# A change to a kernel

A Trainium2 kernel in raw Bass. Each change is traced through the code before it is run; then its result is given, and at the end why.

## The inputs

The reference program's inputs, by name, type and shape:

~~~text
x: float32 [8, 128, 512]
ctx_4096: float32 [8, 128, 512]
pos_BxS2: int32 [8, 128]
mask_BxSxS2_bk0: bool [8, 128, 128]
mask_Bx1x4096_ff1: float32 [8, 1, 512]
mask_BxSxS2_ik0: int32 [8, 128, 128]
L0_xattn_position_bias: float32 [32, 128, 128]
L0_xattn_ln_weight: float32 [512]
L0_xattn_w_q: float32 [4096, 512]
L0_xattn_w_k: float32 [4096, 512]
L0_xattn_w_v: float32 [4096, 512]
L0_xattn_w_out: float32 [512, 4096]
L0_ffn_W_base: float32 [512, 512]
L0_ffn_b_base: float32 [512]
L0_ffn_W_router: float32 [8, 512]
L0_ffn_b_router: float32 [8]
L0_ffn_lora_A: float32 [8, 512, 16]
L0_ffn_lora_B: float32 [8, 16, 512]
L1_xattn_Wq: float32 [64, 128]
L1_xattn_bq: float32 [64]
L1_xattn_Wk: float32 [64, 128]
L1_xattn_bk: float32 [64]
L1_xattn_Wv: float32 [64, 128]
L1_xattn_bv: float32 [64]
L1_xattn_Wo: float32 [128, 64]
L1_xattn_bo: float32 [128]
L1_ffn_weight: int8 [512, 512]
L1_ffn_weight_scales: float16 [512]
L1_ffn_bias: float16 [1, 512]
L2_xattn_Wq: float32 [512, 4096]
L2_xattn_Wk: float32 [512, 1024]
L2_xattn_Wv: float32 [512, 1024]
L2_xattn_Wo: float32 [4096, 512]
L2_ffn_w1: float32 [1376, 512]
L2_ffn_w2: float32 [1376, 512]
L2_ffn_w3: float32 [512, 1376]
L3_xattn_Wq: float32 [512, 4096]
L3_xattn_Wk: float32 [512, 1024]
L3_xattn_Wv: float32 [512, 1024]
L3_xattn_Wo: float32 [4096, 512]
L3_xattn_q_norm_w: float32 [128]
L3_xattn_k_norm_w: float32 [128]
L3_ffn_A_w: float32 [512, 512]
L3_ffn_B_w: float32 [512, 512]
L3_ffn_Wq_w: float32 [16, 512]
L3_ffn_keys: float32 [64, 16]
~~~

## The kernel

This version passes the check below. Parts that the changes do not touch are left out, as marked.

~~~python
import math
from contextlib import ExitStack
import numpy as np
import concourse.bass as bass
from concourse import mybir
F32 = mybir.dt.float32
F32R = mybir.dt.float32r
BF16 = mybir.dt.bfloat16
F16 = mybir.dt.float16
I32 = mybir.dt.int32
I8 = mybir.dt.int8
U8 = mybir.dt.uint8
# ... lines 13 to 19 left out
NT = NB * P
BANK = 512
H = 32
# ... lines 23 to 32 left out
class Steps:
    def __init__(self, engine, sem, base=0):
        self.engine, self.sem, self.base, self.n = engine, sem, base, 0
    def mark(self, ins):
        ins.then_inc(self.sem, 1)
        self.n += 1
    def wait(self):
        self.engine.wait_ge(self.sem, self.base + self.n)
class Stage:
    def __init__(self, nc, name):
        self.nc, self.name, self.ctx, self.sems = nc, name, ExitStack(), []
    def sem(self, name):
        s = self.nc.alloc_semaphore(name=f"{self.name}_{name}")
        self.sems.append(s)
        return s
# ... lines 48 to 59 left out
class Norm:
    def __init__(self, st, space):
# ... lines 62 to 64 left out
        self.var, self.rstd, self.half = space[:, 8, :], space[:, 9, :], space[:, 10, :]
        self.var_ready, self.rstd_ready = st.sem("var_ready"), st.sem("rstd_ready")
        self.half_set = st.sem("half_set")
# ... lines 68 to 84 left out
class TransposedNorm:
    def __init__(self, nc, st, x, ident, h_t, banks, space, h, lnw_in=None, h2=None, sq=None):
        self.nc, self.x, self.ident, self.h_t, self.lnw_in, self.h, self.h2, self.sq = nc, x, ident, h_t, lnw_in, h, h2, sq
        self.tp = [bank.rearrange("p (c n) -> p c n", c=DC) for bank in banks]
        self.norm = Norm(st, space)
        self.rms = lnw_in is not None
        self.src = h2 if self.rms else h
        self.h_ready, self.tp_ready, self.hi_done, self.lo_done, self.own = (
            st.sem(n) for n in ("h_ready", "tp_ready", "hi_done", "lo_done", "norm_own"))
        if self.rms:
            self.ssq, self.ms, self.r2, self.lnw = (space[:, (i + 11) * NB:(i + 11) * NB + n]
                                                    for i, n in enumerate((NB, NB, NB, DC)))
            self.lnw_loaded, self.ssq_ready, self.ms_ready, self.r2_ready, self.ln_ready = (
                st.sem(n) for n in ("lnw_loaded", "ssq_ready", "rms_ready", "r2_ready", "ln_ready"))
# ... lines 99 to 142 left out
    def on_tensor(self, pe):
        for b in range(NB):
# ... lines 145 to 147 left out
            for c in range(DC):
                ins = self.nc.tensor.transpose(self.tp[b % 4][:, c, :], self.src[:, b, c * P:(c + 1) * P], self.ident[:, :])
            ins.then_inc(self.tp_ready, 1)
        pe.wait_ge(self.lo_done, NB)
    def on_scalar(self, act):
# ... lines 153 to 161 left out
        for b in range(NB):
# ... lines 163 to 165 left out
            if self.rms:
                for c in range(DC):
                    ins = nc.scalar.activation(dst[:, c, :], tile[:, c, :], ACT.Copy, scale=self.lnw[:, c:c + 1])
            else:
                ins = nc.scalar.activation(dst, tile, ACT.Copy)
# ... lines 171 to 179 left out
class Rounding:
    SCALE = 2.0 ** 60
    def __init__(self, nc, st, at, flat_in, rounded, first, sizes):
# ... lines 183 to 190 left out
        cols = blocks * NF4_BLOCK
        self.w = at("nf_w", [P, 2, cols])
        self.t = at("nf_t", [P, NF4_RING, cols], BF16)
        self.acc = at("nf_acc", [P, 2, cols])
# ... lines 195 to 197 left out
        self.loaded = [st.sem("nf_loaded0"), st.sem("nf_loaded1")]
        self.stored = [st.sem("nf_stored0"), st.sem("nf_stored1")]
        self.shifts_set, self.own, self.v_ready, self.t_ready, self.t_used, self.done = (
            st.sem(n) for n in ("nf_shifts_set", "nf_own", "nf_v_ready", "nf_t_ready", "nf_t_used", "nf_done"))
# ... lines 202 to 215 left out
    def on_scalar(self, act, count):
        for unit in range(self.act_at, min(self.act_at + count, len(self.sizes) * NF4_UNITS)):
# ... lines 218 to 232 left out
            cols = slice(0, self.width(p))
            self.nc.scalar.activation(self.t[:, m % NF4_RING, cols], self.w[:, p % 2, cols], ACT.Identity,
                                      bias=self.shifts[:, u - 2:u - 1], scale=self.SCALE).then_inc(self.t_ready, 1)
        self.act_at += count
    def on_vector(self, dve, count):
        nc = self.nc
        for unit in range(self.dve_at, min(self.dve_at + count, len(self.sizes) * NF4_UNITS)):
            p, u = unit // NF4_UNITS, unit % NF4_UNITS
            cols, blocks = slice(0, self.width(p)), self.sizes[p]
            w, acc = self.w[:, p % 2, cols], self.acc[:, p % 2, cols]
# ... lines 243 to 264 left out
            else:
# ... lines 266 to 268 left out
                c, t = self.terms[i][1], self.t[:, m % NF4_RING, cols]
# ... lines 270 to 312 left out
def bias_attention_stage(nc, x, ident, ctx_t, h_t, free_at, x_in, ident_in, ctxt_in, pieces_in, mask_in, bias_in, lnw_in,
                         nf4):
    st = Stage(nc, "a0")
    KB = 1024
# ... lines 317 to 351 left out
    raw_loaded = [st.sem(f"raw_loaded{n}") for n in range(4)]
    ctx_loaded = [st.sem(f"ctx_loaded{n}") for n in range(DC)]
    bias_loaded = [st.sem("bias_loaded0"), st.sem("bias_loaded1")]
    (x_loaded, ident_loaded, lnw_loaded, mask_loaded, ctx_hi, ctx_lo, split_own, split_done, a_ready, kept, added, bias_ready,
     neg_set, s_ready, s_used, shift_ready, exp_done, inv_ready, norm_done, t_ready, pt_done, o_ready, o_hi, o_taken, own,
     own_norm, ln_ready, ssq_ready, ms_ready, r2_ready, h_ready, hp_ready, h_hi, h_lo) = (st.sem(n) for n in (
         "x_loaded ident_loaded lnw_loaded mask_loaded ctx_hi ctx_lo split_own split_done a_ready kept added bias_ready "
         "neg_set s_ready s_used shift_ready exp_done inv_ready norm_done t_ready pt_done o_ready o_hi o_taken own "
         "own_norm ln_ready ssq_ready ms_ready r2_ready h_ready hp_ready h_hi h_lo").split())
    weights, tiles = bias_weights(), bias_tiles()
    split_count = counted(weights)
    made_count = counted(tiles)
    kept_count = counted([key for key in tiles if key[0] != "o"])
    added_count = counted([key for key in tiles if key[0] == "o"])
    def bank(key):
        return pa[:, (made_count[key] - 1) % BIAS_RING, :]
    with nc.Block() as block:
# ... lines 369 to 390 left out
        def _(pool):
            def split(key):
                n = split_count[key] - 1
                kind, i = key
                src = raw[:, n % 4, :]
                if kind in "kq":
                    dst = wqk[:, "qk".index(kind)]
                    if i > 0:
                        pool.wait_ge(a_ready, made_count[kind, i - 1, 1])
                elif kind == "v":
                    dst = wv[:, :, :, i % 4, :]
                    if i >= 4:
                        pool.wait_ge(a_ready, made_count["v", i // 4 - 1, NB - 1])
                else:
                    dst = wo[:, i % 2]
                    pool.wait_ge(a_ready, made_count["o", i // 2 - 1, NB - 1] if i >= 2 else made_count["q", 0, 0])
                if kind != "o":
                    src = src.rearrange("p (c n) -> p c n", c=DC)
                pool.wait_ge(raw_loaded[n % 4], 16 * (n // 4 + 1))
                nc.gpsimd.tensor_scalar(dst[:, HI], src, 1.0, 0.0, ALU.mult, ALU.add).then_inc(split_own, 1)
                pool.wait_ge(split_own, n + 1)
                nc.gpsimd.tensor_tensor(dst[:, LO], src, dst[:, HI].bitcast(F32), ALU.subtract).then_inc(split_done, 1)
# ... lines 413 to 464 left out
        def _(pe):
            def tile_of(key):
                n = made_count[key] - 1
# ... lines 468 to 473 left out
                return bank(key)
# ... lines 475 to 482 left out
            def turn(kind, n):
                src = h_t if kind == "q" else ctx_t
                pe.wait_ge(split_done, split_count[kind, n])
                for half in range(2):
                    out = tile_of((kind, n, half))
                    for c in range(DC):
                        ins = mm3(nc, out, lambda p: wqk[:, "qk".index(kind), p, c, :],
                                  lambda p: src[:, p, c, half * BANK:(half + 1) * BANK], c == 0, c == DC - 1)
                    ins.then_inc(a_ready, 1)
            def transpose_h(b):
                pe.wait_ge(h_ready, b + 1)
                if b >= 4:
                    pe.wait_ge(h_lo, b - 3)
# ... lines 496 to 498 left out
            def scores(head, t):
# ... lines 500 to 502 left out
                for i in range(4):
                    cols = slice((4 * t + i) * P, (4 * t + i + 1) * P)
                    ins = nc.tensor.matmul(pscore[:, t, i * P:(i + 1) * P], qt[:, cols], kt[:, cols], start=True, stop=True)
# ... lines 506 to 513 left out
            def weigh(head, t):
                pe.wait_ge(pt_done, 2 * head + t + 1)
                cols = slice(head % 4 * P, (head % 4 + 1) * P)
                for i in range(4):
                    ins = nc.tensor.matmul(ptv[:, t, i * P:(i + 1) * P], v[:, head // 4 % 2, 4 * t + i, cols],
# ... lines 519 to 532 left out
            pe.wait_ge(h_lo, NB)
# ... lines 534 to 562 left out
        def _(act):
            def keep(key):
                kind, n, i = key
                dst = v[:, n % 2, i, :] if kind == "v" else (qt if kind == "q" else kt)[:, i * BANK:(i + 1) * BANK]
                act.wait_ge(a_ready, made_count[key])
                nc.scalar.activation(dst, bank(key), ACT.Copy).then_inc(kept, 1)
# ... lines 569 to 574 left out
            for c in range(DC):
                act.wait_ge(ctx_loaded[c], 16)
                nc.scalar.activation(ctx_t[:, HI, c, :], ctx_raw[:, c, :], ACT.Copy).then_inc(ctx_hi, 1)
# ... lines 578 to 591 left out
            for b in range(NB):
                act.wait_ge(hp_ready, b + 1)
                nc.scalar.activation(h_t[:, HI, :, b * P:(b + 1) * P], ph[b % 4], ACT.Copy).then_inc(h_hi, 1)
# ... lines 595 to 602 left out
            for h in range(H):
                for t in range(2):
                    act.wait_ge(t_ready, 2 * h + t + 1)
                    nc.scalar.activation(pt[:, t, :], ptv[:, t, :], ACT.Copy).then_inc(pt_done, 1)
# ... lines 607 to 612 left out
                if h % 2 == 0 and h > 0:
                    act.wait_ge(a_ready, made_count["o", h // 2 - 1, NB - 1])
                for t in range(2):
                    act.wait_ge(o_ready, 2 * h + t + 1)
                    nc.scalar.activation(ot[:, h % 2, HI, t * BANK:(t + 1) * BANK], ptv[:, t, :], ACT.Copy).then_inc(o_hi, 1)
# ... lines 618 to 627 left out
        def _(dve):
            steps = Steps(dve, own)
            def rest_of_h(b):
                dve.wait_ge(h_hi, b + 1)
                dst = h_t[:, :, :, b * P:(b + 1) * P]
                nc.vector.tensor_tensor(dst[:, LO], ph[b % 4], dst[:, HI].bitcast(F32), ALU.subtract).then_inc(h_lo, 1)
# ... lines 634 to 650 left out
            def rest_of_o(head, t):
                dve.wait_ge(o_hi, 2 * head + t + 1)
                cols = slice(t * BANK, (t + 1) * BANK)
                nc.vector.tensor_tensor(ot[:, head % 2, LO, cols], ptv[:, t, :], ot[:, head % 2, HI, cols].bitcast(F32),
                                        ALU.subtract).then_inc(o_taken, 1)
            def add_output(n, b):
                key = ("o", n, b)
                dve.wait_ge(a_ready, made_count[key])
                if n > 0:
                    dve.wait_ge(added, added_count["o", n - 1, b])
                nc.vector.tensor_tensor(x[:, b, :], bank(key), x[:, b, :], ALU.add).then_inc(added, 1)
# ... lines 662 to 666 left out
            norm.stats_on_vector(nc, Steps(dve, own_norm), x)
# ... lines 668 to 740 left out
def latent_attention_stage(nc, x, ident, ctx_t, h_t, free_at, pieces_in, kq_norm_in):
    st = Stage(nc, "a3")
    KB = 1024
# ... lines 744 to 764 left out
    top, shift, total, inv, qms, qsc, half = (next_at(n, [P, NB]) for n in (
        "top", "shift", "total", "inv", "qms", "qsc", "half"))
# ... lines 767 to 774 left out
    raw_loaded = [st.sem(f"raw_loaded{n}") for n in range(4)]
    (kqw_loaded, const_set, kw_ready, split_own, split_done, a_ready, kv_copied, kept, q_hi, kt_hi, taken, squared, ss_ready, qsc_ready,
     ks_own, ks_ready, krs_ready, kn_ready, s_ready, shift_ready, exp_done, inv_ready, norm_done, t_ready, pt_done,
     o_ready, o_hi, o_taken, own, own_norm, h_ready, hp_ready, h_hi, h_lo) = (st.sem(n) for n in (
         "kqw_loaded const_set kw_ready split_own split_done a_ready kv_copied kept q_hi kt_hi taken squared ss_ready qsc_ready "
         "ks_own ks_ready krs_ready kn_ready s_ready shift_ready exp_done inv_ready norm_done t_ready pt_done "
         "o_ready o_hi o_taken own own_norm h_ready hp_ready h_hi h_lo").split())
    weights, tiles = latent_weights(), latent_tiles()
    split_count = counted(weights)
    made_count = counted(tiles)
# ... lines 785 to 788 left out
    def bank(key):
        return pa[:, (made_count[key] - 1) % LATENT_RING, :]
    def blocks(part, i):
        return 4 * (part % 2) + 2 * i, part // 2
    with nc.Block() as block:
# ... lines 794 to 803 left out
        def _(pool):
            def split(key):
                n = split_count[key] - 1
                kind, i = key
                src = raw[:, n % 4, :]
                if kind == "q":
                    dst = wq
                    if i > 0:
                        pool.wait_ge(a_ready, made_count["q", i - 1, 1])
                elif kind in "kv":
                    dst = wkv[:, :, :, "kv".index(kind), :]
                    if i > 0:
                        pool.wait_ge(a_ready, made_count["kv", i - 1, 3, 1])
                else:
                    dst = wo[:, i % 2]
                    if i >= 2:
                        pool.wait_ge(a_ready, made_count["o", i // 2 - 1, NB - 1])
                if kind != "o":
                    src = src.rearrange("p (c n) -> p c n", c=DC)
                pool.wait_ge(raw_loaded[n % 4], 16 * (n // 4 + 1))
                nc.gpsimd.tensor_scalar(dst[:, HI], src, 1.0, 0.0, ALU.mult, ALU.add).then_inc(split_own, 1)
                pool.wait_ge(split_own, n + 1)
                nc.gpsimd.tensor_tensor(dst[:, LO], src, dst[:, HI].bitcast(F32), ALU.subtract).then_inc(split_done, 1)
# ... lines 827 to 876 left out
        def _(pe):
            def tile_of(key):
                n = made_count[key] - 1
# ... lines 880 to 885 left out
                return bank(key)
            def keys_and_values(n, part, i):
# ... lines 888 to 890 left out
                src = (ctx_t, h_t)[s]
                pe.wait_ge(split_done, split_count["v", n])
                for m in range(2):
                    b = first + m
                    for c in range(DC):
                        ins = mm3(nc, out[:, m * 2 * P:(m + 1) * 2 * P], lambda p: src[:, p, c, b * P:(b + 1) * P],
# ... lines 897 to 918 left out
            def transpose_h(b):
                pe.wait_ge(h_ready, b + 1)
                if b >= 4:
                    pe.wait_ge(h_lo, b - 3)
# ... lines 923 to 966 left out
            pe.wait_ge(h_lo, NB)
# ... lines 968 to 1023 left out
        def _(act):
            def copy_keys(n, part, i):
                key, m = ("kv", n, part, i), 4 * n + part
                act.wait_ge(a_ready, made_count[key])
                src = bank(key).rearrange("p (b w n) -> p b w n", b=2, w=2)
                if kept_count[key] >= 3:
                    act.wait_ge(ks_own, kept_count[key] - 2)
                nc.scalar.activation(k2[:, i, :, :], src[:, :, 0, :], ACT.Square)
                nc.scalar.activation(kn[:, m % 2, 2 * i:2 * i + 2, :], src[:, :, 0, :], ACT.Copy).then_inc(kv_copied, 1)
            def keep_values(n, part, i):
                first, s = blocks(part, i)
                key = ("kv", n, part, i)
                src = bank(key).rearrange("p (b w n) -> p b w n", b=2, w=2)
                nc.scalar.activation(v[:, n % 2, first:first + 2, s, :], src[:, :, 1, :], ACT.Copy).then_inc(kept, 1)
            def queries_hi(head, half):
                key, cols = ("q", head, half), slice(half * BANK, (half + 1) * BANK)
                act.wait_ge(a_ready, made_count[key])
                nc.scalar.activation(q2[:, cols], bank(key), ACT.Square).then_inc(squared, 1)
                nc.scalar.activation(qt[:, HI, cols], bank(key), ACT.Copy).then_inc(q_hi, 1)
            def keys_hi(n, part):
                first, s = blocks(part, 0)
                key = ("kt", n, part)
                act.wait_ge(a_ready, made_count[key])
                nc.scalar.activation(kt[:, n % 2, HI, first:first + 4, s, :], bank(key).rearrange("p (b n) -> p b n", b=4),
                                     ACT.Copy, scale=kw[:, :]).then_inc(kt_hi, 1)
# ... lines 1049 to 1055 left out
            def copy_weights(head, t):
                act.wait_ge(t_ready, 4 * head + t + 1)
                nc.scalar.activation(pt[:, t, :], ptv[:, t % 2, :], ACT.Copy).then_inc(pt_done, 1)
# ... lines 1059 to 1065 left out
            for b in range(NB):
                act.wait_ge(hp_ready, b + 1)
                nc.scalar.activation(h_t[:, HI, :, b * P:(b + 1) * P], ph[b % 4], ACT.Copy).then_inc(h_hi, 1)
            keys_hi(0, 0)
            for part in range(2, 4):
                act.wait_ge(a_ready, made_count["kt", 0, part - 2])
# ... lines 1072 to 1085 left out
            for h in range(H):
# ... lines 1087 to 1104 left out
                if h % 2 == 0 and h > 0:
                    act.wait_ge(a_ready, made_count["o", h // 2 - 1, NB - 1])
                for t in range(2):
                    act.wait_ge(o_ready, 2 * h + t + 1)
                    nc.scalar.activation(ot[:, h % 2, HI, t * BANK:(t + 1) * BANK], ptv[:, t, :], ACT.Copy).then_inc(o_hi, 1)
# ... lines 1110 to 1114 left out
        def _(dve):
            steps, key_steps = Steps(dve, own), Steps(dve, ks_own)
            def rest_of_h(b):
                dve.wait_ge(h_hi, b + 1)
                dst = h_t[:, :, :, b * P:(b + 1) * P]
                nc.vector.tensor_tensor(dst[:, LO], ph[b % 4], dst[:, HI].bitcast(F32), ALU.subtract).then_inc(h_lo, 1)
# ... lines 1121 to 1133 left out
            def rest_of_keys(n, part):
# ... lines 1135 to 1138 left out
                nc.vector.scalar_tensor_tensor(dst[:, LO], bank(key).rearrange("p (b n) -> p b n", b=4), kw[:, :],
                                               dst[:, HI].bitcast(F32), ALU.mult, ALU.subtract).then_inc(taken, 1)
            def rest_of_queries(head, half):
                key, cols = ("q", head, half), slice(half * BANK, (half + 1) * BANK)
                dve.wait_ge(q_hi, q_count[key])
                nc.vector.tensor_tensor(qt[:, LO, cols], bank(key), qt[:, HI, cols].bitcast(F32), ALU.subtract
                                        ).then_inc(taken, 1)
            def mean_squares(head):
                key = ("ss", head)
                dve.wait_ge(a_ready, made_count[key])
                nc.vector.tensor_scalar(qms[:, :], bank(key)[:, 0:NB], P * 1e-6, None, ALU.add).then_inc(ss_ready, 1)
# ... lines 1150 to 1163 left out
            def rest_of_o(head, t):
                dve.wait_ge(o_hi, 2 * head + t + 1)
                cols = slice(t * BANK, (t + 1) * BANK)
                nc.vector.tensor_tensor(ot[:, head % 2, LO, cols], ptv[:, t, :], ot[:, head % 2, HI, cols].bitcast(F32),
                                        ALU.subtract).then_inc(o_taken, 1)
            def add_output(n, b):
                key = ("o", n, b)
                dve.wait_ge(a_ready, made_count[key])
                if n > 0:
                    dve.wait_ge(taken, taken_count["o", n - 1, b])
                nc.vector.tensor_tensor(x[:, b, :], bank(key), x[:, b, :], ALU.add).then_inc(taken, 1)
            dve.wait_ge(const_set, 2)
            norm.stats_on_vector(nc, Steps(dve, own_norm), x)
# ... lines 1177 to 1256 left out
    return [(h // 2 - 1, b) for b in range(4, NB)] if h else []
def rope_tiles():
    def halves(kind, *heads):
        return [(kind, n, half) for n in heads for half in range(2)]
    order = [("v", 0, b) for b in range(NB)] + halves("r", 0, 1) + halves("k", 0, 1, 2, 3)
    order += [("v", 1, b) for b in range(NB)] + halves("k", 4, 5, 6) + halves("q", 0) + halves("k", 7) + halves("q", 1)
    for h in range(H + 1):
        order += halves("q", h + 2) if h + 2 < H else []
        order += [("o", *key) for key in rope_outputs(h)]
    return order
def rope_attention_stage(nc, x, ident, ctx_t, h_t, where, pieces_in, mask_in, pos_in, iota_in, tables_in, nf4):
    st = Stage(nc, "a2")
    KB = 1024
    def at(offset, name, shape, dt=F32):
        return nc.alloc_sbuf_tensor_at(f"a2_{name}", shape, dt, offset=offset)
    ctx_at, ht_at, free_at = where
    kt_at, v_at, wv_at = free_at, free_at + 32 * KB, free_at + 96 * KB
    kt = at(kt_at, "kt", [P, 8, NT])
    v = at(v_at, "v", [P, NB, 8 * P])
    cos = at(free_at + 64 * KB, "cos", [P, NT])
    sin = at(free_at + 68 * KB, "sin", [P, NT])
    rot = at(free_at + 72 * KB, "rot", [P, 2, 2, BANK])
    raw = at(free_at + 80 * KB, "raw", [P, 4, D])
    wqk = at(free_at + 88 * KB, "wqk", [P, 2, 2, DC, P], F32R)
    pos_i = at(kt_at, "pos_i", [P, NT], I32)
    pos = at(kt_at + 4 * KB, "pos", [P, NT])
    below = at(kt_at + 8 * KB, "below", [P, NT])
    mask = at(kt_at + 12 * KB, "mask", [P, NB, P], I32)
    hn = at(kt_at + 16 * KB, "hn", [P, NB, D])
    hot = at(ht_at, "hot", [P, DC, NT], F32R)
    pair = at(ht_at + 16 * KB, "pair", [P, 2, DC, 2, P], F32R)
    tab = at(ht_at + 24 * KB, "tab", [P, DC, 2, P])
    wv = at(wv_at, "wv", [P, 2, DC, 4, P], F32R)
    qt = at(wv_at, "qt", [P, NT])
    wo = at(wv_at + 4 * KB, "wo", [P, 3, 2, D], F32R)
    ot = at(ctx_at, "ot", [P, 3, 2, NT], F32R)
    prob = at(ctx_at + 24 * KB, "prob", [P, NB, P])
    pt = at(ctx_at + 28 * KB, "pt", [P, 2, BANK])
    place = [free_at + 112 * KB]
    def next_at(name, shape, dt=F32):
        size = int(np.prod(shape[1:])) * (2 if dt == BF16 else 4)
        place[0] += -(-size // 32) * 32
        return at(place[0] - -(-size // 32) * 32, name, shape, dt)
    neg = next_at("neg", [P, NB, P], BF16)
    ident_bf = next_at("ident_bf", [P, P], BF16)
    top, shift, total, inv = (next_at(n, [P, NB]) for n in ("top", "shift", "total", "inv"))
    space = next_at("space", [P, 11 * NB])
    iota = next_at("iota", [P, DC])
    rounding = Rounding(nc, st, next_at, *nf4)
    pa = st.ps("pa", [P, ROPE_RING, BANK])
    pscore = st.ps("pscore", [P, 2, BANK])
    ptv = st.ps("ptv", [P, 2, BANK])
    ph = [t[:, n, :].rearrange("p (c n) -> p c n", c=DC) for t in (pscore, ptv) for n in range(2)]
    norm = Norm(st, space)
# ... lines 1311 to 1320 stand in the diff
    taken_count = counted([key for key in tiles if key[0] != "v"])
    kept_count = counted([key for key in tiles if key[0] == "v"])
    sum_count = counted([key for key in tiles if key[0] in "kq"])
    turned = [key for key in weights if key[0] in "kq"]
    def bank(key):
        return pa[:, (made_count[key] - 1) % ROPE_RING, :]
    def side(step):
        return (2, 1, 2) if step < 14 else (2, 0, 2)
    with nc.Block() as block:
        @block.sync
        def _(sp):
            for n, key in enumerate(weights):
                if n >= 4:
                    sp.wait_ge(split_done, n - 3)
                sp.dma_start(raw[:, n % 4, :], pieces_in[n, :, :]).then_inc(raw_loaded[n % 4], 16)
                if n == 3:
                    sp.dma_start(pos_i[:, :], pos_in.rearrange("(o b) t -> o (b t)", o=1).broadcast_to([P, NT])
                                 ).then_inc(tab_loaded, 16)
                    sp.dma_start(iota[:, :], iota_in).then_inc(tab_loaded, 16)
                    for w in range(2):
                        sp.dma_start(tab[:, :, w, :], tables_in[w].rearrange("(c p) d -> p c d", p=P)
                                     ).then_inc(tab_loaded, 16)
                    sp.dma_start(mask[:, :, :], mask_in.rearrange("b q k -> q b k")).then_inc(mask_loaded, 16)
        @block.gpsimd
        def _(pool):
            def split(key):
                n = split_count[key] - 1
                kind, i = key
                src = raw[:, n % 4, :]
                if kind in "kq":
                    m = turned.index(key)
                    dst = wqk[:, m % 2]
                    if m >= 2:
                        pool.wait_ge(a_ready, made_count[(*turned[m - 2], 1)])
                elif kind == "v":
                    dst = wv[:, :, :, i % 4, :]
                    if i >= 4:
                        pool.wait_ge(a_ready, made_count["v", 0, NB - 1])
                else:
                    dst = wo[:, i % 3]
                    if i >= 3:
                        pool.wait_ge(a_ready, made_count["o", (i - 3) // 2, NB - 1])
                    else:
                        pool.wait_ge(a_ready, made_count["v", 1, NB - 1])
                if kind != "o":
                    src = src.rearrange("p (c n) -> p c n", c=DC)
                pool.wait_ge(raw_loaded[n % 4], 16 * (n // 4 + 1))
                nc.gpsimd.tensor_scalar(dst[:, HI], src, 1.0, 0.0, ALU.mult, ALU.add).then_inc(split_own, 1)
                pool.wait_ge(split_own, n + 1)
                nc.gpsimd.tensor_tensor(dst[:, LO], src, dst[:, HI].bitcast(F32), ALU.subtract).then_inc(split_done, 1)
            def add_turned(kind, n, half):
                cols = slice(half * BANK, (half + 1) * BANK)
                dst = qt[:, cols] if kind == "q" else kt[:, n, cols]
                slot = (sum_count[kind, n, half] - 1) % 2
                pool.wait_ge(a_taken, taken_count[kind, n, half])
                nc.gpsimd.tensor_tensor(dst, rot[:, slot, 0, :], rot[:, slot, 1, :], ALU.add).then_inc(sum_done, 1)
# ... lines 1377 to 1388 left out
            nc.gpsimd.tensor_scalar(ident_bf[:, :], ident[:, :], 1.0, 0.0, ALU.mult, ALU.add).then_inc(mask_set, 1)
            pool.wait_ge(mask_loaded, 16)
            nc.gpsimd.tensor_scalar(neg[:, :, :], mask[:, :, :], 0.0, NEG, ALU.is_equal, ALU.mult).then_inc(mask_set, 1)
            pool.wait_ge(mask_set, 2)
# ... lines 1393 to 1425 left out
        def _(pe):
            def tile_of(key):
                n = made_count[key] - 1
                if n >= ROPE_RING:
# ... lines 1430 to 1432 left out
                    else:
                        pe.wait_ge(a_taken, taken_count[last])
                return bank(key)
# ... lines 1436 to 1443 left out
            def turn(kind, n, half):
                src = h_t if kind == "q" else ctx_t
# ... lines 1446 to 1448 left out
                for c in range(DC):
                    ins = mm3(nc, out, lambda p: wqk[:, slot, p, c, :],
                              lambda p: src[:, p, c, half * BANK:(half + 1) * BANK], c == 0, c == DC - 1)
# ... lines 1452 to 1459 left out
            def transpose_h(b):
                pe.wait_ge(h_ready, b + 1)
                if b >= 4:
                    pe.wait_ge(h_lo, b - 3)
# ... lines 1464 to 1466 left out
            def scores(head, t):
                if t == 0:
                    pe.wait_ge(sum_done, sum_count["q", head, 1])
# ... lines 1470 to 1473 left out
                for i in range(4):
                    cols = slice((4 * t + i) * P, (4 * t + i + 1) * P)
                    ins = nc.tensor.matmul(pscore[:, t, i * P:(i + 1) * P], qt[:, cols], kt[:, head // 4, cols],
# ... lines 1477 to 1497 left out
                              i == 0, i == 1)
                ins.then_inc(a_ready, 1)
            values(0)
            pe.wait_ge(pair_ready, 1)
            pe.wait_ge(hot_ready, DC)
            for w in range(2):
                table(w, 0)
                table(w, 1)
            for b in range(4):
                transpose_h(b)
            for half in range(2):
                turn("k", 0, half)
            for b in range(4, NB):
                transpose_h(b)
            for n in range(1, 4):
                turn("k", n, 0)
                turn("k", n, 1)
            values(1)
            for n in range(4, 7):
                turn("k", n, 0)
                turn("k", n, 1)
            pe.wait_ge(h_lo, NB)
            turn("q", 0, 0)
            turn("q", 0, 1)
            turn("k", 7, 0)
            turn("k", 7, 1)
            pe.wait_ge(mask_set, 2)
            scores(0, 0)
            scores(0, 1)
            turn("q", 1, 0)
            turn("q", 1, 1)
            pe.wait_ge(v_kept, 2 * NB)
            for h in range(H):
                transpose_weights(h, 0)
                transpose_weights(h, 1)
                if h + 1 < H:
                    scores(h + 1, 0)
                    scores(h + 1, 1)
                if h + 2 < H:
                    turn("q", h + 2, 0)
                weigh(h, 0)
                weigh(h, 1)
                if h + 2 < H:
                    turn("q", h + 2, 1)
                if h % 2:
                    pe.wait_ge(split_done, split_count["o", h])
                    pe.wait_ge(o_taken, 2 * h + 2)
                for key in rope_outputs(h):
                    output(*key)
            for key in rope_outputs(H):
                output(*key)
        @block.scalar
        def _(act):
            def keep_values(quad, b):
# ... lines 1552 to 1557 stand in the diff
                    b = 4 * t + i
                    ins = nc.scalar.activation(prob[:, b, :], pscore[:, t, i * P:(i + 1) * P], ACT.Exp,
                                               bias=shift[:, b:b + 1], accum_out=total[:, b:b + 1])
                ins.then_inc(exp_done, 1)
            for b in range(NB):
                keep_values(0, b)
            act.wait_ge(rounding.shifts_set, 15)
            rounding.load(act, 0)
            rounding.load(act, 1)
# ... lines 1567 to 1577 stand in the diff
                    act.wait_ge(t_ready, 2 * h + t + 1)
# ... lines 1579 to 1584 stand in the diff
                    act.wait_ge(o_ready, 2 * h + t + 1)
# ... lines 1586 to 1591 stand in the diff
        @block.vector
        def _(dve):
            def keep_table(w, half):
                key = ("r", w, half)
                dve.wait_ge(a_ready, made_count[key])
                nc.vector.tensor_scalar((cos, sin)[w][:, half * BANK:(half + 1) * BANK], bank(key), ROOT_SCALE, None,
                                        ALU.mult).then_inc(a_taken, 1)
            def rest_of_h(b):
                dve.wait_ge(h_hi, b + 1)
                dst = h_t[:, :, :, b * P:(b + 1) * P]
                nc.vector.tensor_tensor(dst[:, LO], ph[b % 4], dst[:, HI].bitcast(F32), ALU.subtract).then_inc(h_lo, 1)
            def rotate(kind, n, half):
                key, cols = (kind, n, half), slice(half * BANK, (half + 1) * BANK)
                src, m = bank(key), sum_count[key] - 1
                dve.wait_ge(a_ready, made_count[key])
                if m >= 2:
                    dve.wait_ge(sum_done, m - 1)
# ... lines 1609 to 1617 stand in the diff
                dve.wait_ge(s_ready, 2 * head + t + 1)
                steps.mark(nc.vector.reduce_max(top[:, bs], pscore[:, t, :].rearrange("p (b k) -> p b k", k=P), AX.X))
                steps.wait()
                nc.vector.tensor_scalar(shift[:, bs], top[:, bs], -1.0, None, ALU.mult).then_inc(shift_ready, 1)
            def inverse(head, t):
                bs = slice(4 * t, 4 * t + 4)
                dve.wait_ge(exp_done, 2 * head + t + 1)
                nc.vector.reciprocal(inv[:, bs], total[:, bs]).then_inc(inv_ready, 1)
            def rest_of_o(head, t):
                dve.wait_ge(o_hi, 2 * head + t + 1)
                cols = slice(t * BANK, (t + 1) * BANK)
                nc.vector.tensor_tensor(ot[:, head % 3, LO, cols], ptv[:, t, :], ot[:, head % 3, HI, cols].bitcast(F32),
                                        ALU.subtract).then_inc(o_taken, 1)
            def add_output(n, b):
                key = ("o", n, b)
                dve.wait_ge(a_ready, made_count[key])
                if n > 0:
                    dve.wait_ge(a_taken, taken_count["o", n - 1, b])
                nc.vector.tensor_tensor(x[:, b, :], bank(key), x[:, b, :], ALU.add).then_inc(a_taken, 1)
            norm.stats_on_vector(nc, Steps(dve, own_norm), x)
            dve.wait_ge(tab_loaded, 64)
            steps.mark(nc.vector.tensor_scalar(below[:, :], pos_i[:, :], 0.0, float(MAX_POS), ALU.is_lt, ALU.mult))
            steps.mark(nc.vector.tensor_copy(pos[:, :], pos_i[:, :]))
            steps.wait()
            steps.mark(nc.vector.tensor_tensor(pos[:, :], pos[:, :], below[:, :], ALU.add))
            steps.wait()
            steps.mark(nc.vector.tensor_scalar(pos[:, :], pos[:, :], 0.0, MAX_POS - 1.0, ALU.max, ALU.min))
            steps.mark(nc.vector.tensor_copy(pair[:, HI, :, :, :], tab[:, :, :, :]))
            steps.wait()
            nc.vector.tensor_tensor(pair[:, LO, :, :, :], tab[:, :, :, :], pair[:, HI, :, :, :].bitcast(F32),
                                    ALU.subtract).then_inc(pair_ready, 1)
            for c in range(DC):
                nc.vector.tensor_scalar(hot[:, c, :], pos[:, :], iota[:, c:c + 1], None, ALU.is_equal).then_inc(hot_ready, 1)
            dve.wait_ge(norm.rstd_ready, 1)
            for b in range(NB):
                norm.apply(nc, b, hn[:, b, :], x).then_inc(h_ready, 1)
            for w in range(2):
                keep_table(w, 0)
                keep_table(w, 1)
            for b in range(4):
                rest_of_h(b)
            rotate("k", 0, 0)
            rotate("k", 0, 1)
            for b in range(4, NB):
                rest_of_h(b)
            for n in range(1, 4):
                rotate("k", n, 0)
                rotate("k", n, 1)
            rounding.on_vector(dve, 3 * NB)
            for key in (("k", 4), ("k", 5), ("k", 6), ("q", 0), ("k", 7)):
                rotate(*key, 0)
                rotate(*key, 1)
            shifts(0, 0)
# ... lines 1671 to 1697 left out
            dve.wait_ge(a_taken, taken_count["o", H // 2 - 1, NB - 1])
    st.close()
E0, R0 = 8, 16
def ffn0_stage(nc, x, ident, h_t, base_in, side_in, lora_b_in, b_base_in, b_router_in, ctx_t, ctx_kept):
    st = Stage(nc, "f0")
# ... lines 1703 to 1724 left out
    (loaded, loaded_side, side_split, base_split, side_ready, side_used, own, gate_ready, tr_ready, tr_hi, tr_lo,
     out_ready, out_used, ranked, ctx_stored) = (st.sem(n) for n in (
# ... lines 1727 to 1730 left out
    with nc.Block() as block:
# ... lines 1732 to 1781 left out
        def _(act):
            norm.on_scalar(act)
            for t in range(2):
                act.wait_ge(tr_ready, t + 1)
                nc.scalar.activation(gated[:, HI, 4 * t:4 * t + 4, :].rearrange("p b n -> p (b n)"), p_tr[:, t, :],
                                     ACT.Copy).then_inc(tr_hi, 1)
# ... lines 1788 to 1854 left out
def norm_natural_stage(nc, name, x, h):
    st = Stage(nc, name)
    norm = Norm(st, st.sb("space", [P, 11 * NB]))
    own, done = st.sem("own"), st.sem("done")
# ... lines 1859 to 1871 left out
def patch_attention_stage(nc, x, h, ident, ctx_in, mask_in, wqk_in, wv_in, wo_in, bqk_in, flag_in, bv_in, bo_in):
    st = Stage(nc, "a1")
# ... lines 1874 to 1909 left out
    (w_loaded, w_split, own, split_hi, split, pj_ready, pj_used, q_hi, k_ready, kd_hi, kd_lo, v_ready, vp_hi, vp_ready,
     mask_ready, sc_ready, sc_used, e_ready, exp_done, tr_ready, tr_hi, tr_used, pv_ready, o_ready, o_seen, ot_ready,
     ot_copied, g_ready, g_hi, g_lo, y_ready, y_used, x_done, zeros_set, pool_own, kd_part, mask_seen) = (st.sem(n) for n in names)
    loaded = [st.sem("loaded0"), st.sem("loaded1")]
    mask_again = [st.sem("mask_again0"), st.sem("mask_again1")]
# ... lines 1915 to 1917 left out
    def wait(engine, sem, value):
        if not (isinstance(value, int) and value <= 0):
            engine.wait_ge(sem, value)
# ... lines 1921 to 1932 left out
    with nc.Block() as block:
        @block.sync
        def _(sp):
# ... lines 1936 to 1943 left out
            def load_mask(b, slot, sem):
                sp.dma_start(mask[:, slot, :], mask_in[bass.ds(b, 1), :].broadcast_to([P, D])).then_inc(sem, 16)
# ... lines 1946 to 2085 left out
        def _(act):
            def split_his(b, slot):
                wait(act, pj_ready, b * PJ)
                nc.scalar.activation(hp[:, HI, :], h[:, bass.ds(b, 1), :].rearrange("p o n -> p (o n)"),
                                     ACT.Copy).then_inc(split_hi, 1)
                nc.scalar.activation(cp[:, HI, :], ctx[:, slot, :], ACT.Copy).then_inc(split_hi, 1)
# ... lines 2092 to 2095 left out
            def keys_hi(n, pslot, bslot, s, b):
                act.wait_ge(k_ready, b + 1)
                wait(act, sc_ready, n * 2 - 2)
                for i in range(4):
                    ins = nc.scalar.activation(kd[rows(i), pslot, HI, :, i, :], k32[rows(i), bslot, :, s * P:(s + 1) * P],
                                               ACT.Copy)
                ins.then_inc(kd_hi, 1)
            def values_hi(b, slot):
                act.wait_ge(v_ready, b + 1)
                nc.scalar.activation(vp[:, slot, HI, :, :, 0:DH].rearrange("p s h d -> p (s h) d"),
                                     v32[:, :, :].rearrange("p s (h d) -> p (s h) d", d=DH), ACT.Copy).then_inc(vp_hi, 1)
# ... lines 2107 to 2110 left out
            def weights_hi(n):
                for t in range(2):
                    act.wait_ge(tr_ready, n * 2 + (t + 1))
                    nc.scalar.activation(ep[:, HI, t, :, :].rearrange("p i j -> p (i j)"), ptr[:, t, :], ACT.Copy).then_inc(tr_hi, 1)
            def patch(b, slot, s, has1, has2):
# ... lines 2116 to 2127 left out
                if s == 3:
# ... lines 2129 to 2132 left out
                    nc.scalar.activation(o_all[:, bass.ds(b, 1), :].rearrange("p o n -> p (o n)"), pot[0:DK, :],
                                         ACT.Copy).then_inc(ot_copied, 1)
# ... lines 2135 to 2158 left out
            for b in range(NB):
# ... lines 2160 to 2163 left out
                nc.scalar.activation(gp[:, b % 2, HI, :], o_all[:, b, :], ACT.Copy).then_inc(g_hi, 1)
        @block.vector
        def _(dve):
# ... lines 2167 to 2177 left out
            def split_los(b, slot):
                for i, (dst, src) in enumerate(((hp, h[:, bass.ds(b, 1), :].rearrange("p o n -> p (o n)")), (cp, ctx[:, slot, :]))):
                    dve.wait_ge(split_hi, b * 2 + (i + 1))
                    nc.vector.tensor_tensor(dst[:, LO, :], src, dst[:, HI, :].bitcast(F32), ALU.subtract).then_inc(split, 1)
# ... lines 2182 to 2271 left out
def ffn1_stage(nc, x, h, ident_bf, weight_in, scales_in, bias_in):
    st = Stage(nc, "f1")
# ... lines 2274 to 2287 left out
    (loaded, w_ready, own, q_ready, tp_ready, qt_ready, acc_ready, y_ready, x_done) = (st.sem(n) for n in (
        "loaded", "w_ready", "own", "q_ready", "tp_ready", "qt_ready", "acc_ready", "y_ready", "x_done"))
    with nc.Block() as block:
# ... lines 2291 to 2296 left out
        def _(act):
            act.wait_ge(loaded, 48)
            nc.scalar.activation(w[:, :, :], words[:, :, :].bitcast(I8), ACT.Copy).then_inc(w_ready, 1)
            for b in range(NB):
# ... lines 2301 to 2303 left out
                nc.scalar.activation(qt[:, b % 2, :, :].rearrange("p c t -> p (c t)"), tp[:, b % 2, 0:D],
                                     ACT.Copy).then_inc(qt_ready, 1)
# ... lines 2306 to 2353 left out
def ffn2_stage(nc, x, ident, h_t, rounded, ctx_t, ctx_kept):
    st = Stage(nc, "f2")
# ... lines 2356 to 2359 left out
    cols = st.sb("cols", [P, 2, DC, P])
# ... lines 2361 to 2368 left out
    loaded = [st.sem("loaded0"), st.sem("loaded1")]
    (ctx_loaded, tr_ready, tr_hi, tr_used, g_ready, silu_done, a_done, g_used, a_hi, a_lo, d_ready, d_used, own) = (
        st.sem(n) for n in ("ctx_loaded", "tr_ready", "tr_hi", "tr_used", "g_ready", "silu_done", "a_done", "g_used",
# ... lines 2372 to 2375 left out
    with nc.Block() as block:
        @block.sync
        def _(sp):
            def load(start, slot):
                sp.dma_start(rows[:, slot, 0, :], w1[bass.ds(start, P), :]).then_inc(loaded[slot], 16)
                sp.dma_start(rows[:, slot, 1, :], w2[bass.ds(start, P), :]).then_inc(loaded[slot], 16)
                sp.dma_start(cols[:, slot, :, :], w3[:, bass.ds(start, P)].rearrange("(c p) h -> p c h", p=P)
# ... lines 2383 to 2394 left out
        def _(pe):
# ... lines 2396 to 2405 left out
            for n, start in turns:
                pe.wait_ge(loaded[n % 2], (n // 2 + 1) * 48)
                for which in range(3):
# ... lines 2409 to 2411 left out
                    for c in range(DC):
                        src = rows[:, n % 2, which, c * P:(c + 1) * P] if which < 2 else cols[:, n % 2, c, :]
                        ins = nc.tensor.transpose(ptr[:, k % 2, c * P:(c + 1) * P], src, ident[:, :])
# ... lines 2415 to 2433 left out
        def _(act):
            norm.on_scalar(act)
            for n, start in turns:
                for which in range(3):
# ... lines 2438 to 2443 left out
                    nc.scalar.activation(tr_dst(n, which, HI), ptr[:, k % 2, :], ACT.Copy).then_inc(tr_hi, 1)
                for half in range(2):
# ... lines 2446 to 2453 left out
                    nc.scalar.activation(a[:, n % 2, HI, half * BANK:(half + 1) * BANK], a32[:, half, :],
                                         ACT.Copy).then_inc(a_hi, 1)
# ... lines 2456 to 2496 left out
def ffn3_stage(nc, x, ident, h_t, a_in, b_in, router_in, keys_in):
    st = Stage(nc, "f3")
# ... lines 2499 to 2520 left out
    (small_loaded, a_loaded, b_loaded, own, small_split, a_split, b_split, q_ready, q_hi, q_lo, s_ready, shift_ready,
     exp_done, z_ready, z_used, tr_ready, tr_hi, tr_used, o_ready, x_done) = (st.sem(n) for n in (
# ... lines 2523 to 2526 left out
    with nc.Block() as block:
# ... lines 2528 to 2587 left out
        def _(act):
            norm.on_scalar(act)
            for half in range(2):
                act.wait_ge(q_ready, half + 1)
                nc.scalar.activation(q[:, HI, half * BANK:(half + 1) * BANK], pq[0:RD3, :], ACT.Copy).then_inc(q_hi, 1)
# ... lines 2593 to 2595 left out
            for b in range(NB):
# ... lines 2597 to 2599 left out
                nc.scalar.activation(zt[:, b % 2, HI, :, :].rearrange("p c t -> p (c t)"), ptr[:, b % 2, :],
                                     ACT.Copy).then_inc(tr_hi, 1)
        @block.vector
        def _(dve):
# ... lines 2604 to 2612 left out
            for half in range(2):
                dve.wait_ge(q_hi, half + 1)
                cols = slice(half * BANK, (half + 1) * BANK)
                nc.vector.tensor_tensor(q[:, LO, cols], pq[0:RD3, :], q[:, HI, cols].bitcast(F32), ALU.subtract).then_inc(q_lo, 1)
# ... lines 2617 to 2666 left out
def store_stage(nc, x, out):
    st = Stage(nc, "store")
    stored = st.sem("stored")
# ... lines 2670 to 2678 left out
    for kind, n in order:
# ... lines 2680 to 2684 left out
def rope_tables():
    inv_freq = (1.0 / np.float32(10000.0) ** (np.arange(0, P, 2, dtype=np.float32) / np.float32(P))).astype(np.float32)
    freqs = np.arange(MAX_POS, dtype=np.float32)[:, None] * inv_freq[None, :]
    both = np.concatenate([freqs, freqs], axis=1)
    sin = np.sin(both)
    sin[:, :P // 2] *= -1
    return np.stack([np.cos(both), sin]).astype(np.float32)
def program(nc, ins, out):
# ... lines 2693 to 2695 left out
    with ExitStack() as ctx:
# ... lines 2697 to 2704 left out
        with nc.sbuf_tensor("h_t0", [P, 2, DC, NT], F32R) as h_t:
# ... lines 2706 to 2709 left out
        with nc.sbuf_tensor("h_nat", [P, NB, D], F32) as h:
# ... lines 2711 to 2714 left out
            with nc.sbuf_tensor("ident_bf", [P, P], BF16) as ident_bf:
                made = Stage(nc, "ib")
                done = made.sem("done")
# ... lines 2718 to 2724 left out
        with nc.sbuf_tensor("h_t1", [P, 2, DC, NT], F32R) as h_t:
# ... lines 2726 to 2774 left out
~~~

## The check

Each version is built for the chip and then run in the instruction-level simulator with its race detector on. The run must end, and the outputs must be finite and agree with the reference within bounds. A version can fail by a data race, a semaphore race, a deadlock, NaN or inf, wrong values, a read of memory that it has not written, or a refusal by the build. The simulator fills memory that was never written with NaN and refuses most reads of bytes that still belong to an earlier tile.

## Change 1, to the kernel above

~~~diff
--- before.py
+++ after.py
@@ -1311,10 +1311,10 @@
     raw_loaded = [st.sem(f"raw_loaded{n}") for n in range(4)]
     (split_own, split_done, a_ready, a_taken, v_kept, sum_done, s_ready, shift_ready, exp_done, inv_ready, norm_done,
      t_ready, pt_done, o_ready, o_hi, o_taken, own, tab_loaded, mask_loaded, pair_ready, hot_ready, h_ready, hp_ready,
-     h_hi, h_lo, mask_set, own_norm) = (st.sem(n) for n in (
+     h_hi, h_lo, mask_set, own_norm, swapped) = (st.sem(n) for n in (
          "split_own split_done a_ready a_taken v_kept sum_done s_ready shift_ready exp_done inv_ready norm_done "
          "t_ready pt_done o_ready o_hi o_taken own tab_loaded mask_loaded pair_ready hot_ready h_ready hp_ready "
-         "h_hi h_lo mask_set own_norm").split())
+         "h_hi h_lo mask_set own_norm swapped").split())
     weights, tiles = rope_weights(), rope_tiles()
     split_count = counted(weights)
     made_count = counted(tiles)
@@ -1552,6 +1552,13 @@
                 key = ("v", quad, b)
                 act.wait_ge(a_ready, made_count[key])
                 nc.scalar.activation(v[:, b, quad * BANK:(quad + 1) * BANK], bank(key), ACT.Copy).then_inc(v_kept, 1)
+            def swap_halves(kind, n, half):
+                src, m = bank((kind, n, half)), sum_count[kind, n, half] - 1
+                act.wait_ge(a_ready, made_count[kind, n, half])
+                if m >= 2:
+                    act.wait_ge(sum_done, m - 1)
+                nc.scalar.activation(rot[0:64, m % 2, 1, :], src[64:128, :], ACT.Copy)
+                nc.scalar.activation(rot[64:128, m % 2, 1, :], src[0:64, :], ACT.Copy).then_inc(swapped, 1)
             def exps(head, t):
                 act.wait_ge(shift_ready, 2 * head + t + 1)
                 for i in range(4):
@@ -1567,11 +1574,22 @@
             for b in range(NB):
                 act.wait_ge(hp_ready, b + 1)
                 nc.scalar.activation(h_t[:, HI, :, b * P:(b + 1) * P], ph[b % 4], ACT.Copy).then_inc(h_hi, 1)
+                if b == 3:
+                    swap_halves("k", 0, 0)
+                    swap_halves("k", 0, 1)
+            for n in range(1, 4):
+                swap_halves("k", n, 0)
+                swap_halves("k", n, 1)
             for b in range(NB):
                 keep_values(1, b)
                 rounding.on_scalar(act, 3)
+            for key in (("k", 4), ("k", 5), ("k", 6), ("q", 0), ("k", 7)):
+                swap_halves(*key, 0)
+                swap_halves(*key, 1)
             exps(0, 0)
+            swap_halves("q", 1, 0)
             exps(0, 1)
+            swap_halves("q", 1, 1)
             rounding.on_scalar(act, side(0)[0])
             for h in range(H):
                 for t in range(2):
@@ -1579,6 +1597,8 @@
                     nc.scalar.activation(pt[:, t, :], ptv[:, t, :], ACT.Copy).then_inc(pt_done, 1)
                 if h + 1 < H:
                     exps(h + 1, 0)
+                if h + 2 < H:
+                    swap_halves("q", h + 2, 0)
                 if h >= 3:
                     act.wait_ge(a_ready, made_count["o", (h - 3) // 2, NB - 1])
                 for t in range(2):
@@ -1586,6 +1606,8 @@
                     nc.scalar.activation(ot[:, h % 3, HI, t * BANK:(t + 1) * BANK], ptv[:, t, :], ACT.Copy).then_inc(o_hi, 1)
                 if h + 1 < H:
                     exps(h + 1, 1)
+                if h + 2 < H:
+                    swap_halves("q", h + 2, 1)
                 rounding.on_scalar(act, sum(side(h)[1:]) + side(h + 1)[0])
             rounding.on_scalar(act, NF4_UNITS * len(rounding.sizes))
             rounding.finish(act)
@@ -1609,9 +1631,8 @@
                 if m == 0:
                     dve.wait_ge(a_taken, taken_count["r", 1, 1])
                 nc.vector.tensor_tensor(rot[:, m % 2, 0, :], src, cos[:, cols], ALU.mult)
-                nc.vector.tensor_tensor(rot[0:64, m % 2, 1, :], src[64:128, :], sin[0:64, cols], ALU.mult)
-                nc.vector.tensor_tensor(rot[64:128, m % 2, 1, :], src[0:64, :], sin[64:128, cols],
-                                        ALU.mult).then_inc(a_taken, 1)
+                dve.wait_ge(swapped, m + 1)
+                nc.vector.tensor_tensor(rot[:, m % 2, 1, :], rot[:, m % 2, 1, :], sin[:, cols], ALU.mult).then_inc(a_taken, 1)
             steps = Steps(dve, own)
             def shifts(head, t):
                 bs = slice(4 * t, 4 * t + 4)
~~~

### Trace

1. Hunks in order.
   - Hunk 1 allocates one semaphore, `swapped`. Both the target tuple and the name string grow by one, in the same final position.
   - Hunk 2 adds `swap_halves` on the scalar engine. It reads `bank((kind, n, half))` of `pa` in PSUM, writes `rot[..., m % 2, 1, :]`, waits on `a_ready` and `sum_done`, and increments `swapped`.
   - Hunk 3 places swaps for k0 after h block 3, k1 to k3 before `keep_values(1, b)`, then k4, k5, k6, q0, k7, and q1 around `exps(0, t)`.
   - Hunks 4 and 5 place swaps of q(h+2) halves 0 and 1 inside the head loop.
   - Hunk 6 replaces the two half-partition multiplies in `rotate` on the vector engine with a wait on `swapped` and one in-place multiply of `rot` by `sin`.

2. Operand legality. ACTIVATE reads PSUM and writes SBUF, F32 to F32, 512 columns. Input partitions 64..127 go to output 0..63 and the reverse, so each operand takes its partitions from dim 0 and steps one row. The new vector multiply has SBUF inputs `rot[:, slot, 1, :]` and `sin[:, cols]`, both starting at partition 0, so they share a start quadrant. Values: `rot[0:64]` becomes src[64:128] times sin[0:64], and the upper half mirrors it, exactly as the removed lines computed. Arithmetic agrees.

3. Numbering of `swapped`. `sum_count` follows `rope_tiles`, restricted to k and q: k0 half 0 is m=0, k0 half 1 m=1, k1 m=2,3, k2 4,5, k3 6,7, k4 8,9, k5 10,11, k6 12,13, q0 14,15, k7 16,17, q1 18,19, then q2 20,21. The swap calls come in the same order. One engine increments by 1, so `dve.wait_ge(swapped, m + 1)` names the right swap at the first trip (1), a middle one (q0 half 0, 15) and the last (q31 half 1). The last loop swap is at h=29, h+2=31; h=30 and 31 add none. The first activation of each pair carries no increment; the scalar queue is strict FIFO and the second carries it, as in the `exps` loop, where only the last of four does. No second engine increments `swapped`, so no semaphore race arises there.

4. Can a swap overwrite `rot` still in use? At m=2 the slot is 0 again. `act.wait_ge(sum_done, m - 1)` waits for 1, that is, sum 0 complete. Pool's `add_turned` for sum 0 waited on `a_taken`, raised by the in-place multiply of m=0. So the earlier multiply and its reader both precede the new write. For m=0 and 1 the slot is first used: rot lies at free_at+72 KB to +80 KB, while cos and sin end at 72 KB and raw starts at 80 KB. No overlap with those.

5. Is a bank released while a swap still reads it? `tile_of` waits on `a_taken` before rewriting a ring slot. The increment for key m is now on the multiply that follows `wait_ge(swapped, m + 1)`, so both scalar reads have ended by then. The release covers the scalar reader.

6. Deadlock at the opening. The scalar engine copies h blocks 0 to 3, then waits for `a_ready` of k0. The tensor engine does `transpose_h(0..3)` then `turn("k", 0, half)`, needing nothing from h block 4. The vector engine does `rest_of_h(0..3)`, then `rotate("k", 0, 0)`. The order agrees. Next, k1..k3 are turned before `values(1)` and swapped before `keep_values(1, b)`: agrees. `rounding.on_vector(dve, 3 * NB)` follows rotate of k3, and the scalar side's 8 times 3 = 24 units follow the same swaps. Then k4 to k7 appear in one order on all three engines.

7. Deadlock in the head loop. The tensor order is scores(h+1, 0), scores(h+1, 1), turn q(h+2, 0), weigh, turn q(h+2, 1). The scalar order is exps(h+1, 0), swap half 0, o copies, exps(h+1, 1), swap half 1. At h=0, swap q2 half 0 is m=20 and needs `sum_done` 19, that is, q1 half 0 summed, which scores(1) also needs. The printed lines show no cycle. The vector order in lines 1671 to 1697 and Pool's in 1393 to 1425 are left out, so this cannot be closed fully.

8. The two readers of one PSUM bank. At m=0 the vector engine runs `dve.wait_ge(a_ready, made_count[key])` and then `tensor_tensor(rot[:, m % 2, 0, :], src, cos[:, cols], ALU.mult)`, reading all 128 partitions of the bank. The scalar engine runs `act.wait_ge(a_ready, made_count[kind, n, half])` and then reads `src[64:128, :]` and `src[0:64, :]` of that bank. Is there an edge between them? `wait_ge(swapped, m + 1)` stands after the cos multiply, so it orders only the second multiply. The scalar side waits on no vector increment for key m: `sum_done` m-1 concerns m-2.

9. Do they meet in bank and quadrant? `bank(key)` is a [128, 512] F32 slice, 2048 bytes, one whole bank. The scalar halves cover all four quadrants between them, as does the cos multiply. In "PSUM — Partial Sum Buffer" the Trainium skill states that scalar-read against vector-read on one bank and quadrant raises `PSUM_COLLISION`, reads against reads included, and returns wrong data. Both engines can wake on the same `a_ready`.

10. Could something else separate them? For m=2 both also wait `sum_done` 1, which releases both again. Elsewhere a bank with two readers is chained: `rest_of_queries` waits `q_hi`, `rest_of_o` waits `o_hi`, `exps` waits `shift_ready`. In the version before the change all bank reads of a turned tile were on the vector engine, so this sharing is new. Across iterations the scalar engine may lag or lead, but no semaphore forces either side first in the printed lines.

11. Weighing. Numbering, values, `rot` reuse and bank release hold, and the printed instruction orders give no deadlock. The unordered pair of the cos multiply and the swap activations on one PSUM bank stands, starting at k0 half 0. The forecast is a data race in the form of a PSUM bank conflict; the remaining doubt is whether the detector counts two reads.

Verdict before the run: it fails with a data race (chance of passing: 24 in 100).

### Result

The version failed with a data race.

~~~text
PsumBankConflict: PSUM bank conflict (core 0): DVE READ(a2_pa) and the earlier Activation READ(a2_pa) both use PSUM bank 0, partitions 0-31, and nothing orders them: the earlier instruction is Activation instruction #1327 and engine DVE is only synchronized with Activation instructions through #1325.
Prior Instruction I-18615 : ACT Activation out=[dt.float32@a2_rot_14225_set+131584:[[2048, 64], [1, 512]]] in=[dt.float32@a2_pa_set:[[2048, 64], [1, 512]], 0, 1, 0] func=ActivationFunctionType.Copy  update:S[a2_swapped]++1
Current Instruction I-19931 : DVE TensorTensor wait:S[a2_a_taken]>=4 out=[dt.float32@a2_rot_14225_set:[[2048, 128], [1, 512]]] in=[dt.float32@a2_pa_set:[[2048, 128], [1, 512]], dt.float32@a2_cos_14223_set:[[1024, 128], [1, 512]]] op=AluOpType.mult 
~~~

## Trying a fix

Steps 8 and 9 found it: the message's DVE READ is the cos multiply at m=0, and Activation #1327 is a swap read of PSUM bank 0. DVE knows Activation only through #1325. The `swapped` wait must stand before both multiplies.

~~~diff
--- before.py
+++ after.py
@@ -1631,6 +1631,6 @@
                 if m == 0:
                     dve.wait_ge(a_taken, taken_count["r", 1, 1])
+                dve.wait_ge(swapped, m + 1)
                 nc.vector.tensor_tensor(rot[:, m % 2, 0, :], src, cos[:, cols], ALU.mult)
-                dve.wait_ge(swapped, m + 1)
                 nc.vector.tensor_tensor(rot[:, m % 2, 1, :], rot[:, m % 2, 1, :], sin[:, cols], ALU.mult).then_inc(a_taken, 1)
             steps = Steps(dve, own)
~~~

Count m + 1 comes from the second activation of swap m, so both scalar reads precede the cos multiply. `a_taken` still releases the bank after all three reads. Nothing between the old and new wait positions feeds the scalar engine, so the move adds no cycle. The remaining risk is a deadlock from change 1 itself, through the left-out vector or Pool order in the head loop. That risk seems small. Chance of passing: 87 in 100.

The patched version passed the check.

The pass confirms that `wait_ge(swapped, m + 1)` ahead of the cos multiply orders both scalar reads before it, and that no deadlock shows in the simulator; the patched version was not run on a chip. The patch cures the fault. The "must" in the try is too strong for the reported pair: an increment on its cos multiply, with a wait for it on the scalar engine before the swap, would order that pair as well. It gives up the overlap of the cos multiply with the swap copies of the same tile and keeps the rest of the change. The printed lines show no second place to mend.

## Why change 1 failed

The deciding rule is from "PSUM — Partial Sum Buffer" in the Trainium skill: ScalarE and VectorE on one bank and quadrant at once collide, reads against reads included. Before the change, all three reads of a turned tile were on the vector engine, so no pair of engines met there. A chip overlapping them would raise `PSUM_COLLISION` and mostly return wrong data; whether these two overlap in time there is not run.

The trace in hindsight. The forecast was right, by the real cause. Step 8 decided it: `wait_ge(swapped, m + 1)` "stands after the cos multiply, so it orders only the second multiply". Step 9's bank arithmetic holds: 512 F32 values are 2048 bytes, one bank. The result settles step 11's doubt: the checker does count two reads. Step 10's "no semaphore forces either side first" holds for the printed lines. Step 7 left the order in left-out lines open, as it said; the pass of the patched version shows no deadlock in the simulator.

To carry over. When work on a PSUM tile is moved to a second engine, check that every access to that bank and quadrant by the first engine, reads included, is ordered by a wait either after the second engine's accesses or before them, not only the instruction that consumes its result.
